# A change to a kernel

A Trainium2 kernel in raw Bass. Each change is traced through the code before it is run; then its result is given, and at the end why.

## The inputs

From the reference program:

~~~python
kernel_name = 'mk_prb_d2_jaxref_r8_0b889a'
~~~

The reference program's inputs, by name, type and shape:

~~~text
L0_attn_x: float32 [4, 512, 256]
L0_attn_Wz: float32 [256, 256]
L0_attn_bz: float32 [256]
L0_attn_Wn: float32 [256, 256]
L0_attn_bn: float32 [256]
L0_ffn_router_w: float32 [8, 256]
L0_ffn_gate_w: float32 [8, 256, 176]
L0_ffn_up_w: float32 [8, 256, 176]
L0_ffn_down_w: float32 [8, 176, 256]
L0_ffn_s_gate_w: float32 [256, 352]
L0_ffn_s_gate_b: float32 [352]
L0_ffn_s_up_w: float32 [256, 352]
L0_ffn_s_up_b: float32 [352]
L0_ffn_s_down_w: float32 [352, 256]
L0_ffn_s_down_b: float32 [256]
L1_attn_W_DKV_w: float32 [64, 256]
L1_attn_W_DKV_b: float32 [64]
L1_attn_W_UK_w: float32 [2048, 64]
L1_attn_W_UK_b: float32 [2048]
L1_attn_W_UV_w: float32 [2048, 64]
L1_attn_W_UV_b: float32 [2048]
L1_attn_W_KR_w: float32 [64, 128]
L1_attn_W_KR_b: float32 [64]
L1_attn_W_DQ_w: float32 [192, 256]
L1_attn_W_DQ_b: float32 [192]
L1_attn_W_UQ_w: float32 [2048, 192]
L1_attn_W_UQ_b: float32 [2048]
L1_attn_W_QR_w: float32 [64, 128]
L1_attn_W_QR_b: float32 [64]
L1_attn_W_O_w: float32 [256, 2048]
L1_attn_W_O_b: float32 [256]
L1_ffn_w_router: float32 [8, 256]
L1_ffn_wg: float32 [8, 640, 256]
L1_ffn_wu: float32 [8, 640, 256]
L1_ffn_wd: float32 [8, 256, 640]
L1_ffn_sg: float32 [2, 640, 256]
L1_ffn_su: float32 [2, 640, 256]
L1_ffn_sd: float32 [2, 256, 640]
~~~

## The kernel

This version passes the check below. Parts that the changes do not touch are left out, as marked.

~~~python
from contextlib import ExitStack
import concourse.bass as bass
from concourse import mybir
F32 = mybir.dt.float32
F32R = mybir.dt.float32r
I32 = mybir.dt.int32
U32 = mybir.dt.uint32
ALU = mybir.AluOpType
ACT = mybir.ActivationFunctionType
AX = mybir.AxisListType
P = 128
BATCH, SEQ, DIM = 4, 512, 256
TOKENS = BATCH * SEQ
NT = TOKENS // P
TPC = SEQ // P
KD = DIM // P
E = 8
TOPK = 2
MAX_TILES = (TOPK * TOKENS + E * (P - 1)) // P
# ... lines 20 to 25 stand in the diff
S0 = [128, 128, 96]
I1 = 640
C1 = 128
NSH = 2
def split_passes(a, b):
    return [(a[0], b[0]), (a[1], b[0]), (a[0], b[1])]
class Ctx:
    kept, phase = [], []
    def __init__(self, nc, stack):
        self.nc, self.stack = nc, stack
    def sb(self, name, shape, dt=F32):
        t = self.stack.enter_context(self.nc.sbuf_tensor(name, shape, dt))
        return t
    def sem(self, name):
        keep = name.startswith(("out_stored", "scattered", "gathered", "weights_in"))
        s = self.nc.alloc_semaphore(name=name)
        (self.kept if keep else self.phase).append(s)
        return s
def chain(engine, sem):
    count = [0]
    def link(ins):
        count[0] += 1
        ins.then_inc(sem, 1)
        engine.wait_ge(sem, count[0])
    return link
class NormRoute:
    def __init__(self, c, L):
        self.xn = c.sb(f"xn{L}", [P, NT, DIM])
        self.stats = c.sb(f"stats{L}", [P, NT, 6])
        self.mv = c.sb(f"mv{L}", [P, NT, 2])
        self.varp = c.sb(f"varp{L}", [P, NT])
        self.std = c.sb(f"std{L}", [P, NT])
        self.rstd = c.sb(f"rstd{L}", [P, NT])
        self.newton = c.sb(f"newton{L}", [P, NT])
        self.probs = c.sb(f"probs{L}", [P, NT, E])
        self.rexp = c.sb(f"rexp{L}", [P, NT, E])
        self.rmax = c.sb(f"rmax{L}", [P, NT])
        self.rden = c.sb(f"rden{L}", [P, NT])
        self.best = c.sb(f"best{L}", [P, TOPK, NT])
        self.besti = c.sb(f"besti{L}", [P, TOPK, NT])
        self.pick = c.sb(f"pick{L}", [P, TOPK, NT, E])
        self.cand = c.sb(f"cand{L}", [P, NT, E])
        self.mask = c.sb(f"mask{L}", [P, E, NT], F32R)
        self.tot = c.sb(f"tot{L}", [P, E, NT])
        self.rank = c.sb(f"rank{L}", [P, E, NT])
        self.cum = c.sb(f"cum{L}", [P, E, NT])
        self.slotf = c.sb(f"slotf{L}", [P, E, NT])
        self.over = c.sb(f"over{L}", [P, E, NT])
        self.ntile = c.sb(f"ntile{L}", [P, E])
        self.ctile = c.sb(f"ctile{L}", [P, E])
        self.base = c.sb(f"base{L}", [P, E])
        self.slotx = c.sb(f"slotx{L}", [P, TOPK, NT])
        self.tcmp = c.sb(f"tcmp{L}", [1, MAX_TILES, E - 1])
        self.teid = c.sb(f"teid{L}", [1, MAX_TILES])
# ... lines 80 to 103 left out
def norm_route_tensor(pe, G, n, ps):
    for g in range(PAIRS):
# ... lines 106 to 108 left out
        for k in range(KD):
            for j in range(2):
                last = pe.transpose(ps[:, g % 4, k * 256 + j * P:k * 256 + j * P + P],
                                    n.xn[:, 2 * g + j, k * P:(k + 1) * P], G.ident[:, :])
# ... lines 113 to 141 left out
def norm_route_vector(dve, G, n, ps, x, x_landed, softmax):
# ... lines 143 to 147 left out
    for t in range(NT):
        if x_landed is not None and t % TPC == 0:
            dve.wait_ge(x_landed[t // TPC], 16)
# ... lines 151 to 163 left out
    for t in range(NT):
        dve.tensor_scalar(n.xn[:, t, :], x[:, t, :], n.mv[:, t, 0:1], n.rstd[:, t:t + 1],
# ... lines 166 to 190 left out
    for r in range(TOPK):
# ... lines 192 to 205 left out
    for r in range(TOPK):
# ... lines 207 to 225 left out
    for r in range(TOPK):
# ... lines 227 to 230 left out
    link(dve.tensor_tensor(n.tcmp[:, :, :], G.tiota[:, :].unsqueeze(2).to_broadcast([1, MAX_TILES, E - 1]),
                           n.ctile[0:1, 0:E - 1].unsqueeze(1).to_broadcast([1, MAX_TILES, E - 1]), ALU.is_ge))
    link(dve.tensor_reduce(n.teid[:, :], n.tcmp[:, :, :], AX.X, ALU.add))
    dve.tensor_copy(G.eid[:, :], n.teid[:, :]).then_inc(n.eid_ready, 1)
def scatter_gpsimd(pool, G, n, sorted_x):
    for r in range(TOPK):
        pool.wait_ge(n.slots_ready, r + 1)
        for t in range(NT):
            pool.wait_ge(n.xn_ready, t + 1)
            pool.indirect_dma_start(sorted_x[:, :], bass.IndirectOffsetOnAxis(ap=G.slot[:, r, t:t + 1], axis=0),
                                    n.xn[:, t, :], None).then_inc(n.scattered, 16)
class Routed:
    def __init__(self, c, L, hidden, rows, banks):
        self.L, self.I, self.rows, self.n = L, hidden, rows, hidden // rows
# ... lines 245 to 263 left out
        self.y_up = c.sem(f"r{L}_y_up")
        self.y_stored = [c.sem(f"r{L}_y_stored{u}") for u in range(2)]
FIRST, LOOPS = 3, (MAX_TILES - 5) // 2
def tile_steps(engine, step):
    for k in range(FIRST):
        step(0, k)
    with engine.Fori(0, LOOPS) as i:
        step(i, FIRST)
        step(i, FIRST + 1)
    for t in range(FIRST + 2 * LOOPS, MAX_TILES):
        step(0, t)
def exists(i, k):
    return not isinstance(i, int) or 0 <= 2 * i + k < MAX_TILES
def rsync(sp, R, sorted_x, sorted_y, first):
# ... lines 278 to 283 left out
    def store(i, k):
        row = P * (2 * i + k)
        row = row if isinstance(i, int) else sp.snap(row)
        sp.wait_ge(R.y_up, 2 * i + (k + 1))
        sp.dma_start(sorted_y[bass.ds(row, P), :], R.y[:, k % 2, :]).then_inc(R.y_stored[k % 2], 16)
# ... lines 289 to 293 left out
    sp.wait_ge(first[0], first[1])
# ... lines 295 to 297 left out
    for t in range(MAX_TILES - 3, MAX_TILES):
        store(0, t)
    for u in range(2):
        sp.wait_ge(R.y_stored[u], 16 * ((MAX_TILES + 1 - u) // 2))
def rtensor(pe, G, R, W, ps, eid_ready, weights_landed):
# ... lines 303 to 313 left out
    def gate_up(i, k):
# ... lines 315 to 320 left out
        for b in range(R.banks):
            for d in range(KD):
                last = pe.matmul(ps[:, R.gates[k % 2] + b, 0:R.width], R.xT[:, k % 2, d * P:(d + 1) * P],
                                 W[:, bass.ds(at + (d * wide + b * R.width), R.width)],
# ... lines 325 to 334 left out
    def down(i, k):
# ... lines 336 to 338 left out
        if k >= 1:
            pe.wait_ge(R.y_up, 2 * i + k)
        for c in range(R.n):
            last = pe.matmul(ps[:, 7, 0:DIM], R.hT[:, k % 2, c * P:(c + 1) * P],
                             W[0:R.rows, bass.ds(at + (down0 + c * DIM), DIM)], start=(c == 0), stop=(c == R.n - 1))
# ... lines 344 to 361 left out
    down(0, MAX_TILES - 1)
def rscalar(act, R, ps):
# ... lines 364 to 368 left out
        act.wait_ge(R.gu_done, 2 * i + (k + 1))
        src = ps[:, R.gates[k % 2], 0:R.I] if R.banks == 1 else ps[:, 0:gw, 0:R.width]
        dst = R.silu[:, k % 2, :]
        dst = dst if R.banks == 1 else dst.rearrange("p (b w) -> p b w", b=gw)
        act.activation(dst, src, ACT.Silu).then_inc(R.silu_done, 1)
    def y_up(i, k):
        act.wait_ge(R.dn_done, 2 * i + (k + 1))
        if k >= 2:
            act.wait_ge(R.y_stored[k % 2], 16 * i + 16 * (k // 2))
        act.activation(R.y[:, k % 2, :], ps[:, 7, 0:DIM], ACT.Copy).then_inc(R.y_up, 1)
    def step(i, k):
        if exists(i, k + 2):
            x_up(i, k + 2)
        if R.banks > 1 and exists(i, k - 1):
            y_up(i, k - 1)
        if exists(i, k + 1):
            silu(i, k + 1)
        if R.banks == 1 and exists(i, k - 1):
            y_up(i, k - 1)
    x_up(0, 0)
    x_up(0, 1)
    silu(0, 0)
    tile_steps(act, step)
    y_up(0, MAX_TILES - 1)
def rvector(dve, R, ps):
    gw = R.banks // 2 if R.banks > 1 else 1
    def h(i, k):
        dve.wait_ge(R.silu_done, 2 * i + (k + 1))
        s = R.silu[:, k % 2, :]
        up = ps[:, R.gates[k % 2], R.I:2 * R.I] if R.banks == 1 else ps[:, gw:2 * gw, 0:R.width]
        dst, s = (R.h[:, :], s) if R.banks == 1 else (
            R.h[:, :].rearrange("p (b w) -> p b w", b=gw), s.rearrange("p (b w) -> p b w", b=gw))
        dve.tensor_tensor(dst, up, s, ALU.mult).then_inc(R.h_done, 1)
    def h_up(i, k):
        dve.wait_ge(R.h_tr, 2 * i + (k + 1))
        n = min(R.n, 4)
        if R.n > 4:
            dve.tensor_copy(R.hT[:, k % 2, 4 * P:R.n * P], ps[0:R.rows, 6, 0:(R.n - 4) * P])
        dve.tensor_copy(R.hT[:, k % 2, 0:n * P], ps[0:R.rows, 5, 0:n * P]).then_inc(R.h_up, 1)
    def step(i, k):
        h_up(i, k)
        if exists(i, k + 1):
            h(i, k + 1)
    h(0, 0)
    tile_steps(dve, step)
def gather_gpsimd(pool, G, R, sorted_y, first, second, gathered):
    for u in range(2):
        pool.wait_ge(R.y_stored[u], 16 * ((MAX_TILES + 1 - u) // 2))
    for t in range(NT):
        for r, dst in enumerate((first, second)):
# ... lines 419 to 427 stand in the diff
        dve.scalar_tensor_tensor(out=acc[:, t, :], in0=second[:, t, :], scalar=G.weight[:, 1, t:t + 1],
                                 in1=acc[:, t, :], op0=ALU.mult, op1=ALU.add).then_inc(summed, 1)
class LoopChain:
    def __init__(self, engine, sem, i, per):
        self.engine, self.sem, self.i, self.per, self.k = engine, sem, i, per, 0
    def __call__(self, ins):
        self.k += 1
        ins.then_inc(self.sem, 1)
        self.engine.wait_ge(self.sem, self.per * self.i + self.k)
    def close(self):
        assert self.k == self.per
def split_gpsimd(pool, raw, hi, lo, landed, steps, count):
    if landed is not None:
        pool.wait_ge(landed, 16)
    pool.tensor_copy(hi, raw).then_inc(steps, 1)
    pool.wait_ge(steps, count + 1)
    pool.tensor_tensor(lo, raw, hi, ALU.subtract).then_inc(steps, 1)
    return count + 2
def make_constants(nc, c, G):
    G.ident = c.sb("ident", [P, P])
    G.tri = c.sb("tri", [P, P])
    G.upper = c.sb("upper", [P, P], F32R)
    G.ones = c.sb("ones", [P, P], F32R)
    G.fones = c.sb("fones", [P, NT])
    G.zeros = c.sb("zeros", [P, DIM])
    G.eiota_i = c.sb("eiota_i", [P, NT, E], I32)
    G.eiota = c.sb("eiota", [P, NT, E])
    G.mult_i = c.sb("mult_i", [P, NT], I32)
    G.mult128 = c.sb("mult128", [P, NT])
    G.tiota_i = c.sb("tiota_i", [1, MAX_TILES], I32)
    G.tiota = c.sb("tiota", [1, MAX_TILES])
    G.weight = c.sb("weight", [P, TOPK, NT])
    G.slot = c.sb("slot", [P, TOPK, NT], U32)
    G.eid = c.sb("eid", [1, MAX_TILES], I32)
    filled, made = c.sem("filled"), c.sem("made")
    with nc.Block() as block:
        @block.gpsimd
        def _(pool):
            pool.memset(G.ident[:, :], 0.0).then_inc(filled, 1)
            pool.memset(G.tri[:, :], 1.0).then_inc(filled, 1)
            pool.memset(G.ones[:, :].bitcast(F32), 1.0).then_inc(filled, 1)
            pool.memset(G.fones[:, :], 1.0).then_inc(filled, 1)
            pool.memset(G.zeros[:, :], 0.0).then_inc(filled, 1)
            pool.iota(G.eiota_i[:, :, :], [[0, NT], [1, E]], base=0, channel_multiplier=0).then_inc(filled, 1)
            pool.iota(G.mult_i[:, :], [[P, NT]], base=0, channel_multiplier=0).then_inc(filled, 1)
            pool.iota(G.tiota_i[:, :], [[1, MAX_TILES]], base=0, channel_multiplier=0).then_inc(filled, 1)
            pool.wait_ge(filled, 8)
            pool.affine_select(out=G.ident[:, :], in_=G.ident[:, :], compare_op=ALU.not_equal, fill=1.0, base=0,
                               pattern=[[-1, P]], channel_multiplier=1).then_inc(made, 1)
            pool.affine_select(out=G.tri[:, :], in_=G.tri[:, :], compare_op=ALU.is_gt, fill=0.0, base=0,
                               pattern=[[1, P]], channel_multiplier=-1).then_inc(made, 1)
            pool.tensor_copy(G.eiota[:, :, :], G.eiota_i[:, :, :]).then_inc(made, 1)
            pool.tensor_copy(G.mult128[:, :], G.mult_i[:, :]).then_inc(made, 1)
            pool.tensor_copy(G.tiota[:, :], G.tiota_i[:, :]).then_inc(made, 1)
            pool.wait_ge(made, 5)
            pool.tensor_copy(G.upper[:, :], G.tri[:, :]).then_inc(made, 1)
            pool.wait_ge(made, 6)
def layer0(nc, G, ps, A, sorted_x, sorted_y, x_dram):
    with ExitStack() as stack:
        c = Ctx(nc, stack)
        n = NormRoute(c, 0)
# ... lines 489 to 494 stand in the diff
            (KD * (2 * DIM + 2 * SI0), KD * (2 * DIM + 2 * SI0) + len(S0) * DIM, len(S0))))
        z, keep, s = (raw[:, i * KD * SEQ:(i + 1) * KD * SEQ].rearrange("p (k c) -> p k c", k=KD) for i in range(3))
        gw_hi, gw_lo = (c.sb(f"gru_{s}", [P, KD, 2 * DIM], F32R) for s in ("hi", "lo"))
        gb, gbn, gb05 = c.sb("gru_b", [P, 4]), c.sb("gru_nb", [P, 2]), c.sb("gru_b05", [P, 2])
        su_hi, su_lo = (c.sb(f"sgu_{s}", [P, KD, 2 * SI0], F32R) for s in ("hi", "lo"))
        sd_hi, sd_lo = (c.sb(f"sd_{s}", [P, len(S0), DIM], F32R) for s in ("hi", "lo"))
        sb = c.sb("sgu_b", [P, 2 * len(S0)])
        db, db_hi, db_lo = (c.sb(f"db_{s}", [1, DIM], d) for s, d in (("w", F32), ("hi", F32R), ("lo", F32R)))
        h = c.sb("gru_h", [P, KD, SEQ])
        hf = c.sb("sh_h", [P, len(S0), SEQ])
        hs_hi, hs_lo = (c.sb(f"sh_{s}", [P, len(S0), SEQ], F32R) for s in ("hi", "lo"))
        x_landed = [c.sem(f"x_landed{i}") for i in range(BATCH)]
        (gw_in, gb_in, su_in, sd_in, sb_in, db_in, experts_in, zeroed, wsplit, gru_free, gru_mm, gates_done, gru_chain,
         gru_h, gate_done, up_done, silu_done, hf_done, hhi_done, hs_split, htr_done, down_done, bias_ready, summed) = (
            c.sem(f"{s}_0") for s in ("gw_in", "gb_in", "su_in", "sd_in", "sb_in", "db_in", "experts_in", "zeroed", "wsplit",
                              "gru_free", "gru_mm", "gates_done", "gru_chain", "gru_h", "gate_done", "up_done",
                              "silu_done", "hf_done", "hhi_done", "hs_split", "htr_done", "down_done", "bias_ready",
                              "summed"))
        gathered = [c.sem(f"gathered0_{g}") for g in range(BATCH)]
        GATE, UP = [6, 4, 6], [7, 5, 7]
        acc_flat = G.acc[:, :, :].rearrange("p t d -> p (t d)")
        x_flat = x[:, :, :].rearrange("p t d -> p (t d)")
        ps_flat = ps[:, :, :].rearrange("p b c -> p (b c)")
        CHUNK = TPC * DIM
        with nc.Block() as block:
            @block.sync
            def _(sp):
                for i in range(BATCH):
                    sp.dma_start(x[:, i * TPC:(i + 1) * TPC, :],
                                 x_dram[i * SEQ:(i + 1) * SEQ, :].rearrange("(t p) d -> p t d", p=P)
                                 ).then_inc(x_landed[i], 16)
                sp.dma_start(n.rw[:, :, :], A["L0_router"]).then_inc(n.rw_landed, 16)
                sp.dma_start(gw[:, :, :], A["gru_w"]).then_inc(gw_in, 16)
                sp.dma_start(gb[:, :], A["gru_b"]).then_inc(gb_in, 16)
                sp.dma_start(su[:, :, :], A["s0_gu"]).then_inc(su_in, 16)
                sp.dma_start(sd[:, :, :], A["s0_d"]).then_inc(sd_in, 16)
                sp.dma_start(sb[:, :], A["s0_b"]).then_inc(sb_in, 16)
                sp.dma_start(db[:, :], A["s0_db"]).then_inc(db_in, 16)
                sp.dma_start(sorted_x.rearrange("(p a) d -> p a d", p=P),
                             G.zeros[:, :].unsqueeze(1).to_broadcast([P, MAX_TILES, DIM])).then_inc(zeroed, 16)
                sp.dma_start(W[:, :], A["e0"]).then_inc(experts_in, 16)
                rsync(sp, R, sorted_x, sorted_y, (n.scattered, 16 * TOPK * NT))
            @block.gpsimd
            def _(pool):
                k = split_gpsimd(pool, gw[:, :, :], gw_hi[:, :, :], gw_lo[:, :, :], gw_in, wsplit, 0)
                k = split_gpsimd(pool, su[:, :, :], su_hi[:, :, :], su_lo[:, :, :], su_in, wsplit, k)
                k = split_gpsimd(pool, sd[:, :, :], sd_hi[:, :, :], sd_lo[:, :, :], sd_in, wsplit, k)
# ... lines 542 to 553 stand in the diff
                            w2 = [w[:, k, m * P:(m + 1) * P] for w in (gw_hi, gw_lo)]
                            x2 = [a[:, k, bass.ds(SEQ * i, SEQ)] for a in (G.xT_hi, G.xT_lo)]
                            for q, (a, b) in enumerate(split_passes(w2, x2)):
                                last = pe.matmul(ps[:, m, :], a, b, start=(k == 0 and q == 0),
                                                 stop=(k == KD - 1 and q == 2))
                        last.then_inc(gru_mm, 1)
                    for ci, rows in enumerate(S0):
                        if ci == 2:
                            pe.wait_ge(hf_done, 3 * i + 1)
                        for part, bank, done in ((0, GATE[ci], gate_done), (SI0, UP[ci], up_done)):
                            for k in range(KD):
                                w2 = [w[:, k, part + ci * P:part + ci * P + rows] for w in (su_hi, su_lo)]
                                x2 = [a[:, k, bass.ds(SEQ * i, SEQ)] for a in (G.xT_hi, G.xT_lo)]
                                for q, (a, b) in enumerate(split_passes(w2, x2)):
                                    last = pe.matmul(ps[0:rows, bank, :], a, b, start=(k == 0 and q == 0),
                                                     stop=(k == KD - 1 and q == 2))
                            last.then_inc(done, 1)
                    pe.wait_ge(gru_h, 2 * i + 2)
                    pe.wait_ge(hf_done, 3 * i + 2)
                    for j in range(TPC):
                        for e in range(KD):
                            last = pe.transpose(ps[:, 4 + j // 2, (j % 2) * DIM + e * P:(j % 2) * DIM + (e + 1) * P],
                                                h[:, e, j * P:(j + 1) * P], G.ident[:, :])
                    last.then_inc(htr_done, 1)
                    pe.wait_ge(hs_split, 3 * i + 3)
                    for j in range(TPC):
                        out = ps[:, j // 2, (j % 2) * DIM:(j % 2 + 1) * DIM]
                        pe.matmul(out, G.ones[0:1, :], db_hi[:, :], start=True, stop=False)
                        pe.matmul(out, G.ones[0:1, :], db_lo[:, :], start=False, stop=False)
                        for ci, rows in enumerate(S0):
                            h2 = [a[0:rows, ci, j * P:(j + 1) * P] for a in (hs_hi, hs_lo)]
                            w2 = [w[0:rows, ci, :] for w in (sd_hi, sd_lo)]
# ... lines 586 to 600 stand in the diff
                                       ).then_inc(gates_done, 1)
                        act.activation(keep[:, e, :], ps[:, e, :], ACT.Sigmoid, bias=gbn[:, e:e + 1], scale=-1.0
                                       ).then_inc(gates_done, 1)
                    for e in range(KD):
                        act.wait_ge(gru_mm, 4 * i + (e + 3))
                        act.activation(s[:, e, :], ps[:, KD + e, :], ACT.Sigmoid, bias=gb[:, KD + e:KD + e + 1]
                                       ).then_inc(gates_done, 1)
                    def silu(ci):
                        rows = S0[ci]
                        act.wait_ge(gate_done, 3 * i + (ci + 1))
                        act.activation(hf[0:rows, ci, :], ps[0:rows, GATE[ci], :], ACT.Silu,
                                       bias=sb[0:rows, ci:ci + 1]).then_inc(silu_done, 1)
                    def round_h(ci):
                        rows = S0[ci]
                        act.wait_ge(hf_done, 3 * i + (ci + 1))
                        act.activation(hs_hi[0:rows, ci, :], hf[0:rows, ci, :], ACT.Copy).then_inc(hhi_done, 1)
                    silu(0)
                    silu(1)
                    round_h(0)
# ... lines 620 to 626 stand in the diff
                norm_route_vector(dve, G, n, ps, x, x_landed, True)
                dve.wait_ge(gb_in, 16)
                dve.wait_ge(sb_in, 16)
# ... lines 630 to 636 stand in the diff
                        link(dve.scalar_tensor_tensor(out=s[:, e, :], in0=ps[:, KD + e, :], scalar=gb05[:, e:e + 1],
                                                      in1=s[:, e, :], op0=ALU.add, op1=ALU.max))
                        link(dve.tensor_tensor(z[:, e, :], z[:, e, :], s[:, e, :], ALU.mult))
                        dve.tensor_tensor_scan(h[:, e, :], keep[:, e, :], z[:, e, :], 0.5, ALU.mult,
                                               ALU.add).then_inc(gru_h, 1)
                    def shared(ci):
                        rows = S0[ci]
                        dve.wait_ge(up_done, 3 * i + (ci + 1))
                        dve.wait_ge(silu_done, 3 * i + (ci + 1))
                        dve.scalar_tensor_tensor(out=hf[0:rows, ci, :], in0=ps[0:rows, UP[ci], :],
                                                 scalar=sb[0:rows, 3 + ci:4 + ci], in1=hf[0:rows, ci, :],
                                                 op0=ALU.add, op1=ALU.mult).then_inc(hf_done, 1)
                    def rest(ci):
                        rows = S0[ci]
                        dve.wait_ge(hhi_done, 3 * i + (ci + 1))
                        dve.tensor_tensor(hs_lo[0:rows, ci, :], hf[0:rows, ci, :], hs_hi[0:rows, ci, :],
                                          ALU.subtract).then_inc(hs_split, 1)
                    gru(0)
                    shared(0)
                    gru(1)
                    shared(1)
                    rest(0)
                    shared(2)
                    rest(1)
                    rest(2)
                    dve.wait_ge(htr_done, i + 1)
                    link(dve.tensor_tensor(acc_flat[:, bass.ds(CHUNK * i, CHUNK)], ps_flat[:, 4 * 512:6 * 512],
                                           x_flat[:, bass.ds(CHUNK * i, CHUNK)], ALU.add))
                    dve.wait_ge(down_done, i + 1)
# ... lines 666 to 674 stand in the diff
        n = NormRoute(c, 1)
        NC = I1 // C1
        wide, down0, stride = 2 * I1, KD * 2 * I1, KD * 2 * I1 + NC * DIM
        raw = c.sb("s1_raw", [P, stride])
        w_hi, w_lo = c.sb("s1_hi", [P, stride], F32R), c.sb("s1_lo", [P, stride], F32R)
        hf = c.sb("s1_h", [P, 2, SEQ])
        hs_hi, hs_lo = c.sb("s1_hs_hi", [P, NC, SEQ], F32R), c.sb("s1_hs_lo", [P, NC, SEQ], F32R)
        (raw_in, wsplit, round_done, up_done, gate_done, silu_done, hf_done, hhi_done, hs_split, down_done,
         acc_free) = (c.sem(f"{s}_1") for s in (
             "raw_in", "wsplit", "round_done", "up_done", "gate_done", "silu_done", "hf_done",
             "hhi_done", "hs_split", "down_done", "acc_free"))
        half = stride // 2
        with nc.Block() as block:
            @block.sync
            def _(sp):
                sp.dma_start(n.rw[:, :, :], A["L1_router"]).then_inc(n.rw_landed, 16)
                sp.dma_start(raw[:, :], A["s1"][:, 0, :]).then_inc(raw_in, 16)
                sp.wait_ge(wsplit, 2)
                sp.dma_start(raw[:, :], A["s1"][:, 1, :]).then_inc(raw_in, 16)
            @block.gpsimd
            def _(pool):
                split_gpsimd(pool, raw[:, :], w_hi[:, :], w_lo[:, :], raw_in, wsplit, 0)
                scatter_gpsimd(pool, G, n, sorted_x)
                pool.wait_ge(n.scattered, 16 * TOPK * NT)
            def down(pe, i, ci):
                if ci == 0:
                    pe.wait_ge(acc_free, i + 1)
                pe.wait_ge(hs_split, NC * i + (ci + 1))
                for t in range(TPC):
                    h2 = [a[:, ci, t * P:(t + 1) * P] for a in (hs_hi, hs_lo)]
                    w2 = [w[:, down0 + ci * DIM:down0 + (ci + 1) * DIM] for w in (w_hi, w_lo)]
                    for q, (a, b) in enumerate(split_passes(h2, w2)):
                        last = pe.matmul(ps[:, 4 + t, 0:DIM], a, b, start=(ci == 0 and q == 0),
                                         stop=(ci == NC - 1 and q == 2))
                return last
            @block.tensor
            def _(pe):
                norm_route_tensor(pe, G, n, ps)
                for j in range(NSH):
                    pe.wait_ge(wsplit, 2 + 2 * j)
                    with pe.Fori(j * BATCH, (j + 1) * BATCH) as i:
                        for ci in range(NC):
                            pe.wait_ge(hf_done, NC * i + (ci + 1))
                            for part, bank, done in ((0, 2 * (ci % 2), gate_done), (I1, 2 * (ci % 2) + 1, up_done)):
                                for k in range(KD):
                                    at = k * wide + part + ci * P
                                    w2 = [w[:, at:at + P] for w in (w_hi, w_lo)]
                                    x2 = [a[:, k, bass.ds(SEQ * i - SEQ * BATCH * j, SEQ)]
                                          for a in (G.xT_hi, G.xT_lo)]
                                    for q, (a, b) in enumerate(split_passes(w2, x2)):
# ... lines 725 to 731 left out
                pe.wait_ge(acc_free, NSH * BATCH + 1)
            @block.scalar
            def _(act):
                norm_route_scalar(act, G, n, ps, False)
                for j in range(NSH):
                    if j > 0:
                        act.wait_ge(down_done, j * BATCH)
# ... lines 739 to 741 left out
                    with act.Fori(j * BATCH, (j + 1) * BATCH) as i:
# ... lines 743 to 757 left out
            def _(dve):
                dve.sem_inc(acc_free, 1)
                dve.sem_inc(hf_done, 2)
                norm_route_vector(dve, G, n, ps, G.acc, None, False)
                for j in range(NSH):
# ... lines 763 to 769 left out
                    with dve.Fori(j * BATCH, (j + 1) * BATCH) as i:
# ... lines 771 to 785 left out
                        tiles = G.acc[:, bass.ds(TPC * i - TPC * BATCH * j, TPC), :]
                        dve.tensor_tensor(tiles, ps[:, 4:8, 0:DIM], tiles, ALU.add).then_inc(acc_free, 1)
def layer1_routed(nc, G, ps, A, sorted_x, sorted_y, W):
    with ExitStack() as stack:
        c = Ctx(nc, stack)
        R = Routed(c, 1, I1, C1, 4)
        weights_in, ready = c.sem("weights_in"), c.sem("ready")
        with nc.Block() as block:
            @block.sync
            def _(sp):
                rsync(sp, R, sorted_x, sorted_y, (ready, 1))
            @block.gpsimd
            def _(pool):
                pool.sem_inc(ready, 1)
                for e in range(E):
                    pool.dma_start(W[:, e * R.stride:(e + 1) * R.stride],
# ... lines 802 to 804 left out
            def _(pe):
                rtensor(pe, G, R, W, ps, ready, weights_in)
# ... lines 807 to 818 left out
def attention(nc, G, ps, A, sorted_y, out_dram, stored):
    with ExitStack() as stack:
# ... lines 821 to 829 left out
        with ExitStack() as first:
            f = Ctx(nc, first)
# ... lines 832 to 842 left out
        v1 = c.sb("v1", [P, TPC, P], F32R)
        v0 = c.sb("v0", [P, TPC, P], F32R)
        qb = c.sb("qb", [P, NT, HEADS])
        G.U = (U_hi, U_lo)
        project_latents(nc, G, ps, cq, ckv, vall, v1, v0, qb, onesrow, obias, (dq_hi, dq_lo), (dk_hi, dk_lo), dq_b, dk_b)
        attend(nc, c, G, ps, sorted_y, out_dram, stored, (N_hi, N_lo), M, cq, ckv, vall, v1, v0, qb)
# ... lines 849 to 933 left out
def project_latents(nc, G, ps, cq, ckv, vall, v1, v0, qb, onesrow, obias, dq, dk, dq_b, dk_b):
    with ExitStack() as stack:
# ... lines 936 to 943 left out
        with nc.Block() as block:
            @block.tensor
            def _(pe):
                pe.matmul(ps[:, 4, 0:DIM], onesrow[:, :], obias[:, :], start=True, stop=True).then_inc(ob_mm, 1)
                for b in range(BATCH + 1):
                    if b < BATCH:
# ... lines 950 to 964 left out
                    if b >= 1:
                        a, bank = b - 1, 4 * ((b - 1) % 2)
                        pe.wait_ge(ckv_lo, a + 1)
                        for part in range(2):
                            for t in range(TPC):
# ... lines 970 to 975 left out
                        for t in range(TPC):
# ... lines 977 to 984 left out
            def _(act):
                act.wait_ge(ob_mm, 1)
                act.activation(obias_all[:, :], ps[:, 4, 0:DIM], ACT.Copy).then_inc(ob_up, 1)
                for b in range(BATCH + 1):
                    if b < BATCH:
# ... lines 990 to 997 left out
                    if b >= 1:
                        a, bank = b - 1, 4 * ((b - 1) % 2)
                        act.wait_ge(tr_mm, 2 * a + 1)
                        act.activation(vall[:, 0, a * TPC:(a + 1) * TPC, :],
                                       ps[:, bank + 3, :].rearrange("p (t c) -> p t c", t=TPC)[:, :, 0:KVC], ACT.Copy
                                       ).then_inc(vall_hi, 1)
            @block.vector
            def _(dve):
                for b in range(BATCH + 1):
                    if b < BATCH:
# ... lines 1008 to 1017 left out
                    if b >= 1:
                        a, bank = b - 1, 4 * ((b - 1) % 2)
                        dve.wait_ge(tr_mm, 2 * a + 2)
                        dve.tensor_copy(vall[:, 1, a * TPC:(a + 1) * TPC, :],
                                        ps[:, bank + 2, :].rearrange("p (t c) -> p t c", t=TPC)[:, :, 0:KVC]
                                        ).then_inc(vall_lo, 1)
                        dve.wait_ge(qb_mm, b)
                        dve.tensor_copy(qb[:, a * TPC:(a + 1) * TPC, :],
                                        ps[:, bank, 0:TPC * HEADS].rearrange("p (t h) -> p t h", t=TPC)
                                        ).then_inc(qb_up, 1)
            @block.gpsimd
            def _(pool):
# ... lines 1030 to 1033 left out
                for b in range(BATCH):
# ... lines 1035 to 1038 left out
                    tiles = G.acc[:, b * TPC:(b + 1) * TPC, :]
                    pool.tensor_tensor(tiles, tiles, obias_all[:, :].unsqueeze(1).to_broadcast([P, TPC, DIM]), ALU.add
                                       ).then_inc(ob_add, 1)
                    pool.wait_ge(ob_add, b + 1)
def attend(nc, c, G, ps, sorted_y, out_dram, stored, N, M, cq, ckv, vall, v1, v0, qb):
    ckc = [c.sb(f"ckc_{s}", [P, SEQ], F32R) for s in ("hi", "lo")]
    qs = c.sb("qs", [P, 4, SEQ], F32R)
    mx, full, shift = c.sb("mx", [P, TPC]), c.sb("full", [P, TPC]), c.sb("shift", [P, 2, TPC])
    diag = c.sb("diag", [P, 2, TPC, P], F32R)
# ... lines 1048 to 1051 left out
    index, wfix = c.sb("index", [P, TOPK, TPC], U32), c.sb("wfix", [P, TOPK, TPC])
    rows = c.sb("rows", [P, TOPK, TPC, DIM])
    (ckc_hi, ckc_lo, v1_up, v0_up, qp_mm, q_hi, q_lo, mx_mm, mx_done, full_done, shift_done, diag_done, st_mm,
     exps, lo_a, lo_b, pv_mm, drained, inverted, normed, op_mm, oadd, fixed, gathered, summed) = (
         c.sem(f"{s}_at") for s in (
             "ckc_hi", "ckc_lo", "v1_up", "v0_up", "qp_mm", "q_hi", "q_lo", "mx_mm", "mx_done", "full_done",
             "shift_done", "diag_done", "st_mm", "exps", "lo_a", "lo_b", "pv_mm", "drained", "inverted", "normed",
             "op_mm", "oadd", "fixed", "gathered", "summed"))
# ... lines 1060 to 1062 left out
    ROUTED = TOPK * TPC
    def heads(b, h):
        return HEADS * b + h
    def sequences(engine, step, tail):
        for s in range(LEAD):
            step(0, s, False)
        with engine.Fori(0, BATCH - 1) as b:
            for s in range(LEAD, HEADS + LEAD):
                step(b, s, False)
        for s in range(LEAD, HEADS + 1):
            step(BATCH - 1, s, True)
        tail(BATCH - 1)
# ... lines 1075 to 1080 left out
    with nc.Block() as block:
        @block.sync
        def _(sp):
            for b in range(BATCH):
                sp.wait_ge(oadd, 2 * b + 2)
                sp.dma_start(out_dram.rearrange("(t p) d -> p t d", p=P)[:, b * TPC:(b + 1) * TPC, :],
                             G.acc[:, b * TPC:(b + 1) * TPC, :]).then_inc(stored, 16)
            sp.wait_ge(stored, 16 * BATCH)
        @block.gpsimd
        def _(pool):
            def make_diag(b, h):
                pool.wait_ge(shift_done, heads(b, h + 1))
                pool.tensor_tensor(diag[:, h % 2, :, :], G.ident[:, :].unsqueeze(1).to_broadcast([P, TPC, P]),
                                   shift[:, h % 2, :].unsqueeze(2).to_broadcast([P, TPC, P]), ALU.mult
# ... lines 1095 to 1101 left out
            def step(b, s, last):
                k = s % HEADS
                if k == 0 and s < HEADS or s == HEADS and not last:
                    here = b + s // HEADS
                    if s == HEADS:
                        pool.wait_ge(summed, ROUTED * b + ROUTED)
                    pool.tensor_copy(index[:, :, :], G.slot[:, :, bass.ds(TPC * here, TPC)]).then_inc(fixed, 1)
                    pool.tensor_copy(wfix[:, :, :], G.weight[:, :, bass.ds(TPC * here, TPC)]).then_inc(fixed, 1)
# ... lines 1110 to 1112 left out
                if k < ROUTED and not (last and s >= HEADS):
                    r, j = k % TOPK, k // TOPK
                    pool.indirect_dma_start(rows[:, r, j, :], None, sorted_y[:, :],
                                            bass.IndirectOffsetOnAxis(ap=index[:, r, j:j + 1], axis=0)
                                            ).then_inc(gathered, 16)
# ... lines 1118 to 1135 left out
        def _(pe):
            def q_proj(b, p, first=False):
                if not first:
# ... lines 1139 to 1149 left out
            def maxima(b, h, half, first=False):
                if half == 0:
                    pe.wait_ge(q_lo, heads(b, h + 1))
                if not first:
# ... lines 1154 to 1159 left out
            def scores(b, h, half, first=False):
# ... lines 1161 to 1165 left out
                if not first:
# ... lines 1167 to 1174 left out
            def values(b, h, half, first=False):
                if half == 0:
                    if not first:
# ... lines 1178 to 1182 left out
                for i in range(HALF):
# ... lines 1184 to 1186 left out
                    for q, (u, v) in enumerate(((v1, p_hi), (v1, p_lo), (v0, p_hi))):
                        done = pe.matmul(ps[:, PVB, :], u[:, t, :], v[:, half, cols],
                                         start=(t == 0 and q == 0), stop=(t == TPC - 1 and q == 2))
# ... lines 1190 to 1202 left out
            def step(b, s, last):
                here, more, first = not (last and s >= HEADS), not (last and s + 1 >= HEADS), begins(b) and s == 0
                if more:
                    maxima(b, s + 1, 0)
                if not first:
                    values(b, s - 1, 0, begins(b) and s == 1)
                if here:
                    scores(b, s, 0, first)
                if more:
                    maxima(b, s + 1, 1)
                if not first:
# ... lines 1214 to 1216 left out
                if here:
                    scores(b, s, 1, first)
# ... lines 1219 to 1231 left out
        def _(act):
# ... lines 1233 to 1240 left out
            def fix_values(here):
                act.activation(v1[:, :, 0:KVC], vall[:, 0, bass.ds(TPC * here, TPC), :].bitcast(F32), ACT.Copy
# ... lines 1243 to 1274 left out
                    q_up(b, (s + 3) // 2)
            q_up(0, 0)
            q_up(0, 1)
            fix_keys(0)
            fix_values(0)
            sequences(act, step, nothing)
        @block.vector
        def _(dve):
            def q_rest(b, p):
                for r in range(2):
                    h = 2 * p + r
                    dve.wait_ge(q_hi, heads(b, h + 1))
                    dve.tensor_tensor(qs[KVC:P, h % 4, :], ps[r * KVC:(r + 1) * KVC, QB, :],
                                      qs[0:KVC, h % 4, :], ALU.subtract).then_inc(q_lo, 1)
            def fix_keys(here):
                dve.tensor_copy(ckc[1][:, :], ckv[1][:, bass.ds(SEQ * here, SEQ)]).then_inc(ckc_lo, 1)
            def fix_values(here):
                dve.tensor_copy(v0[:, :, 0:KVC], vall[:, 1, bass.ds(TPC * here, TPC), :]).then_inc(v0_up, 1)
            def row_max(b, h, half):
                dve.wait_ge(mx_mm, 2 * HEADS * b + (2 * h + half + 1))
                dve.tensor_reduce(mx[:, 2 * half:2 * half + 2], ps[:, 0:2, :], AX.X, ALU.max).then_inc(mx_done, 1)
            def row_shift(b, h):
                bias = qb[:, bass.ds(TPC * (b + h // HEADS), TPC), h % HEADS]
                dve.wait_ge(mx_done, 2 * HEADS * b + (2 * h + 2))
                dve.tensor_tensor(full[:, :], mx[:, :], bias, ALU.add).then_inc(full_done, 1)
                dve.wait_ge(full_done, heads(b, h + 1))
                dve.tensor_tensor(shift[:, h % 2, :], bias, full[:, :], ALU.subtract).then_inc(shift_done, 1)
            def invert(b, s):
                p, half = normalised(s)
                dve.wait_ge(drained, 2 * HEADS * b + 4 * (p + 1))
                part = den[:, p % 2, half * HC:(half + 1) * HC]
                dve.reciprocal(part, part).then_inc(inverted, 1)
            def add_output(b, half):
                dve.wait_ge(op_mm, 2 * b + (half + 1))
                dve.wait_ge(summed, ROUTED * b + ROUTED)
                tiles = G.acc[:, bass.ds(TPC * b + 2 * half, 2), :].rearrange("p t d -> p (t d)")
                dve.tensor_tensor(tiles, ps[:, QB, :], tiles, ALU.add).then_inc(oadd, 1)
            def add_routed(b, k):
                r, j = k % TOPK, k // TOPK
                tile = G.acc[:, bass.ds(TPC * b + j, 1), :].rearrange("p a d -> p (a d)")
                dve.wait_ge(gathered, 16 * ROUTED * b + 16 * ROUTED)
                if r > 0:
                    dve.wait_ge(summed, ROUTED * b + k)
                dve.scalar_tensor_tensor(out=tile, in0=rows[:, r, j, :], scalar=wfix[:, r, j:j + 1], in1=tile,
                                         op0=ALU.mult, op1=ALU.add).then_inc(summed, 1)
            def step(b, s, last):
                here, more = not (last and s >= HEADS), not (last and s + 1 >= HEADS)
                if more:
                    row_max(b, s + 1, 0)
                if s == HEADS + 3:
# ... lines 1325 to 1331 stand in the diff
                    row_shift(b, s + 1)
                if s == HEADS and not last:
                    dve.wait_ge(pv_mm, heads(b, HEADS))
                    fix_values(b + 1)
# ... lines 1336 to 1341 stand in the diff
                if s == HEADS + 3:
                    add_output(b, 1)
                if ROUTED <= s < 2 * ROUTED:
                    add_routed(b, s - ROUTED)
            def tail(b):
                invert(b, HEADS + 1)
                invert(b, HEADS + 2)
                add_output(b, 0)
                add_output(b, 1)
            q_rest(0, 0)
            q_rest(0, 1)
            fix_keys(0)
            fix_values(0)
            row_max(0, 0, 0)
            row_max(0, 0, 1)
            row_shift(0, 0)
            sequences(dve, step, tail)
def program(nc, A, x_dram, out_dram):
    sorted_x = nc.dram_tensor("sorted_x", (SLOTS, DIM), F32, kind="Internal").ap()
    sorted_y = nc.dram_tensor("sorted_y", (SLOTS, DIM), F32, kind="Internal").ap()
    class G:
        pass
    with ExitStack() as stack:
        Ctx.kept, Ctx.phase = [], []
        c = Ctx(nc, stack)
        ps = stack.enter_context(nc.psum_tensor("ps", [P, 8, 512], F32))
        stored = c.sem("out_stored")
        G.acc = c.sb("acc", [P, NT, DIM])
        G.xT_hi = c.sb("xT_hi", [P, KD, TOKENS], F32R)
        G.xT_lo = c.sb("xT_lo", [P, KD, TOKENS], F32R)
        make_constants(nc, c, G)
        layer0(nc, G, ps, A, sorted_x, sorted_y, x_dram)
        layer1_shared(nc, G, ps, A, sorted_x)
        stride1 = KD * 2 * I1 + (I1 // C1) * DIM
        with nc.sbuf_tensor("experts1", [P, E * stride1], F32) as W:
            layer1_routed(nc, G, ps, A, sorted_x, sorted_y, W)
        nc.clear_and_free_semaphores(Ctx.phase)
        nc.all_engine_barrier()
        attention(nc, G, ps, A, sorted_y, out_dram, stored)
def kernel(**inputs):
    import numpy as np
    import concourse.bacc as bacc
    from concourse.bass_utils import run_bass_kernel_spmd
    a = {k: np.asarray(v) for k, v in inputs.items()}
    def rows(w, p=P):
        return w.reshape(-1, p, w.shape[-1]).transpose(1, 0, 2)
    def cols(v):
        out = np.zeros((-(-v.size // P), P), v.dtype)
        out.reshape(-1)[:v.size] = v
        return out.T
# ... lines 1392 to 1441 left out
    return r.results[0]["out"].reshape(BATCH, SEQ, DIM)
~~~

## The check

Each version is built for the chip and then run in the instruction-level simulator with its race detector on. The run must end, and the outputs must be finite and agree with the reference within bounds. A version can fail by a data race, a semaphore race, a deadlock, NaN or inf, wrong values, a read of memory that it has not written, or a refusal by the build. The simulator fills memory that was never written with NaN and refuses most reads of bytes that still belong to an earlier tile. The race detector takes semaphore waits and drains, with what follows from them, as order. Queue order serves between TensorE's matmuls and transposes, except in the row-tile case below; on another engine it does not order a compute instruction's write after an earlier compute instruction's read, whatever the distance. It also counts as data races, when nothing orders them, two engines on one PSUM bank and 32-partition quadrant, reads included; two matmuls from different row tiles of one tiling mode into one bank and quadrant; and two Pool instructions in which different Q7 cores both read or both write the same 16 partitions, the cores being counted from each operand's start partition. A wait on an engine's compute instruction covers its earlier compute instructions. Most reads of SBUF or PSUM bytes last written under another tensor's name are refused, padding included.

## Change 1, to the kernel above

~~~diff
--- before.py
+++ after.py
@@ -20,6 +20,7 @@
 SLOTS = MAX_TILES * P
 EPS = 1e-5
 PAIRS = NT // 2
+EARLY = BATCH // 2
 I0 = 176
 C0 = 88
 SI0 = 352
@@ -419,9 +420,10 @@
             pool.indirect_dma_start(dst[:, t, :], None, sorted_y[:, :],
                                     bass.IndirectOffsetOnAxis(ap=G.slot[:, r, t:t + 1], axis=0)
                                     ).then_inc(gathered[t // TPC], 16)
-def combine_vector(dve, G, acc, first, second, gathered, summed):
-    for t in range(NT):
-        dve.wait_ge(gathered[t // TPC], 16 * TOPK * TPC)
+def combine_vector(dve, G, acc, first, second, gathered, summed, added, g):
+    dve.wait_ge(gathered[g], 16 * TOPK * TPC)
+    dve.wait_ge(added, g + 2)
+    for t in range(g * TPC, (g + 1) * TPC):
         dve.scalar_tensor_tensor(out=acc[:, t, :], in0=first[:, t, :], scalar=G.weight[:, 0, t:t + 1],
                                  in1=acc[:, t, :], op0=ALU.mult, op1=ALU.add).then_inc(summed, 1)
         dve.wait_ge(summed, 2 * t + 1)
@@ -489,6 +491,7 @@
         R = Routed(c, 0, I0, C0, 1)
         x = c.sb("x", [P, NT, DIM])
         W = c.sb("experts0", [P, E * R.stride])
+        first, second = n.xn, W[:, 0:NT * DIM].rearrange("p (t d) -> p t d", d=DIM)
         raw = c.sb("raw", [P, KD * (2 * DIM + 2 * SI0) + len(S0) * DIM])
         gw, su, sd = (raw[:, a:b].rearrange("p (k c) -> p k c", k=k) for a, b, k in (
             (0, KD * 2 * DIM, KD), (KD * 2 * DIM, KD * (2 * DIM + 2 * SI0), KD),
@@ -542,12 +545,12 @@
                 k = split_gpsimd(pool, db[:, :], db_hi[:, :], db_lo[:, :], db_in, wsplit, k)
                 pool.wait_ge(zeroed, 16)
                 scatter_gpsimd(pool, G, n, sorted_x)
-                gather_gpsimd(pool, G, R, sorted_y, n.xn, x, gathered)
+                gather_gpsimd(pool, G, R, sorted_y, first, second, gathered)
             @block.tensor
             def _(pe):
                 norm_route_tensor(pe, G, n, ps)
                 pe.wait_ge(wsplit, 8)
-                with pe.Fori(0, BATCH) as i:
+                def sequence(i):
                     pe.wait_ge(gru_free, i + 1)
                     for m in range(4):
                         for k in range(KD):
@@ -586,15 +589,20 @@
                             for q, (a, b) in enumerate(split_passes(h2, w2)):
                                 last = pe.matmul(out, a, b, start=False, stop=(ci == 2 and q == 2))
                     last.then_inc(down_done, 1)
-                pe.wait_ge(gru_free, BATCH + 1)
+                with pe.Fori(0, EARLY) as i:
+                    sequence(i)
+                pe.wait_ge(gru_free, EARLY + 1)
                 pe.wait_ge(experts_in, 16)
                 rtensor(pe, G, R, W, ps, n.eid_ready, None)
+                pe.wait_ge(R.y_up, MAX_TILES)
+                for i in range(EARLY, BATCH):
+                    sequence(i)
             @block.scalar
             def _(act):
                 norm_route_scalar(act, G, n, ps, True)
                 act.wait_ge(bias_ready, 2)
                 act.wait_ge(sb_in, 16)
-                with act.Fori(0, BATCH) as i:
+                def sequence(i):
                     for e in range(KD):
                         act.wait_ge(gru_mm, 4 * i + (e + 1))
                         act.activation(z[:, e, :], ps[:, e, :], ACT.Sigmoid, bias=gb[:, e:e + 1]
@@ -620,7 +628,11 @@
                     silu(2)
                     round_h(1)
                     round_h(2)
+                with act.Fori(0, EARLY) as i:
+                    sequence(i)
                 rscalar(act, R, ps)
+                for i in range(EARLY, BATCH):
+                    sequence(i)
             @block.vector
             def _(dve):
                 dve.sem_inc(gru_free, 1)
@@ -630,7 +642,7 @@
                 dve.tensor_scalar(gbn[:, :], gb[:, 0:2], -1.0, None, ALU.mult).then_inc(bias_ready, 1)
                 dve.tensor_scalar(gb05[:, :], gb[:, 2:4], 0.5, None, ALU.add).then_inc(bias_ready, 1)
                 dve.wait_ge(bias_ready, 2)
-                with dve.Fori(0, BATCH) as i:
+                def sequence(i):
                     link = LoopChain(dve, gru_chain, i, 5)
                     def gru(e):
                         dve.wait_ge(gates_done, 6 * i + (5 + e))
@@ -666,9 +678,14 @@
                     dve.tensor_tensor(acc_flat[:, bass.ds(CHUNK * i, CHUNK)], ps_flat[:, 0:2 * 512],
                                       acc_flat[:, bass.ds(CHUNK * i, CHUNK)], ALU.add).then_inc(gru_free, 1)
                     link.close()
+                with dve.Fori(0, EARLY) as i:
+                    sequence(i)
                 rvector(dve, R, ps)
-                dve.wait_ge(gru_free, BATCH + 1)
-                combine_vector(dve, G, G.acc, n.xn, x, gathered, summed)
+                sequence(EARLY)
+                combine_vector(dve, G, G.acc, first, second, gathered, summed, gru_free, 0)
+                sequence(EARLY + 1)
+                for g in range(1, BATCH):
+                    combine_vector(dve, G, G.acc, first, second, gathered, summed, gru_free, g)
 def layer1_shared(nc, G, ps, A, sorted_x):
     with ExitStack() as stack:
         c = Ctx(nc, stack)
@@ -1325,7 +1342,7 @@
                     add_output(b, 0)
                 if s % 2 == 0 and s > 0 and not (last and (s + 2) // 2 >= HP):
                     q_rest(b, (s + 2) // 2)
-                if s >= 3:
+                if s >= 3 and s % 2 == 1:
                     invert(b, s)
                 if more:
                     row_max(b, s + 1, 1)
@@ -1336,6 +1353,8 @@
                 if here:
                     dve.wait_ge(exps, 4 * HEADS * b + (4 * s + 2))
                     dve.tensor_tensor(p_lo[:, 0, :], pf[:, 0, :], p_hi[:, 0, :], ALU.subtract).then_inc(lo_a, 1)
+                if s >= 3 and s % 2 == 0:
+                    invert(b, s)
                 if s == HEADS - 1 and not last:
                     dve.wait_ge(st_mm, 2 * HEADS * b + 2 * HEADS)
                     fix_keys(b + 1)
~~~

### Trace

1. Hunks in order.
 - EARLY = 2, a constant.
 - `combine_vector` now handles one group g and takes `added` (passed as `gru_free`). It touches `gathered[g]`, `summed` and acc tiles 4g to 4g+3.
 - `first` is `n.xn`. `second` is a view of the first 4096 columns of `W` (tensor "experts0"), where it was `x`. The gather writes both.
 - PE, ACT and DVE of layer 0: the body of the BATCH loop becomes `sequence(i)`. It runs as `Fori(0, EARLY)`, then the routed expert code, then unrolled for i = 2, 3. Touched: all eight PSUM banks, `gru_free`, `R.y_up`, and every per-sequence semaphore.
 - DVE: combine group 0 runs between sequences 2 and 3, groups 1 to 3 at the end.
 - Attention DVE: `invert` for even s moves after the first `p_lo` subtraction. It touches `den`, `drained` and `inverted`.

2. Sizes of the new view. The routed stride follows KD*2*I + n*DIM, as `stride1` spells out for layer 1. For I0 = 176 and n = 2 that is 704 + 512 = 1216 columns, and E of them make 9728. NT*DIM = 4096 fits. `W` is made with the default dtype F32, as `sorted_y` is, so the gather needs no cast. `second[:, t, :]` is [128, 256], step 1, at column 256t. No new allocation is made.

3. Can the gather overwrite expert weights while PE still reads them? `gather_gpsimd` waits on `R.y_stored[u]` for 16*((40-u)//2), which is 320 and 304 with MAX_TILES = 5112//128 = 39 (20 even tiles, 19 odd). Each store follows `sp.wait_ge(R.y_up, ...)`. ACT's `y_up` follows `act.wait_ge(R.dn_done, ...)`, and the last down matmul precedes that. The Trainium skill's TensorE page states that MATMULs complete in program order, so every earlier reader of `W` is covered. The late `sequence` matmuls read gw, su and sd splits, not `W`. The bytes that combine reads were written under `W`'s own name by the gather, and `gathered[g]` at 16*2*4 = 128 is the full count of its eight DMAs. This closes.

4. `n.xn` as `first`: its scatter readers end before `sp.wait_ge(first[0], first[1])` with 16*TOPK*NT, and the stores that the gather waits on come after that. `x` now stays intact, which the late `x_flat[:, bass.ds(CHUNK * i, CHUNK)]` read needs. The late sequences take activations from `G.xT_hi/lo`, not from `n.xn`.

5. PSUM handover into the routed part. PE waits `gru_free` ≥ 3. DVE supplies 1 at the start, 2 after i = 0 and 3 after i = 1; the third comes from the instruction that last reads banks 0 and 1. That instruction followed `down_done` 2, which followed `hs_split`, `hhi_done` and `hf_done`. So ACT's reads of the gate banks in i = 1 are behind it too.

6. PSUM handover back. Is every routed read finished when sequence 2 writes banks 0 to 3? PE waits `R.y_up` ≥ 39. The steps give `y_up` for tiles 0 to 37 and the final `y_up(0, MAX_TILES - 1)` gives the 39th, so the value is reachable and exact. ACT's last bank 7 read is the one that increments. DVE's last reads of banks 5 and of the up columns end in `h_up` of tile 38, whose hT feeds the final down matmuls and so comes before `dn_done` 39. Part of `down`'s waits is left out, but the hT operand must be ordered there for the unchanged code as well. ACT's `x_up` and `silu` reads precede its last `y_up` on that queue, and a wait covers the earlier instructions. No bank conflict remains.

7. Late counts, i = 2. PE: `gru_free` ≥ 3 (met), `hf_done` ≥ 7 and 8, `gru_h` ≥ 6, `hs_split` ≥ 9. ACT: `gru_mm` ≥ 9 to 12, with 8 supplied before. DVE: `gates_done` ≥ 17 and 18 (12 before, six per sequence), `htr_done` ≥ 3, `down_done` ≥ 3. LoopChain waits 10 + k; two `gru` calls of two links plus one acc link make 5, so `close` holds. For i = 3, PE needs `gru_free` ≥ 4 from DVE's sequence 2. The routed phase touches none of these counters. `bass.ds(SEQ * i, SEQ)` with an int i is a form already used at `attend`'s BATCH-1 tail.

8. Can the new orders deadlock? DVE runs `rvector`, sequence 2, combine 0, sequence 3. ACT runs `rscalar`, then 2, 3. PE runs `rtensor`, waits for y_up, then 2, 3. The final `y_up` needs only routed work and stores from SP. Combine 0 needs `gathered[0]`, from Pool, which needs only SP's stores; no DVE instruction after `rvector` lies in that path. PE's sequence 3 waits on `gru_free` 4, incremented before combine 0 in DVE order. No cycle.

9. Buffers reused across i. ACT's write of z for i = 2 waits `gru_mm` 9, hence PE's `gru_free` 3, hence DVE's scan of i = 1. For hf and hs the same chain goes through `gate_done` and `hf_done`. R's own buffers are separate tensors.

10. combine: `dve.wait_ge(added, g + 2)`: for g = 0, seq 0 made `gru_free` 2; for g = 3 the value is 5, supplied by sequence 3. All increments come from DVE in order, so each wait covers the acc write of chunk g. The t-th pair waits `summed` ≥ 2t+1 between its two operations; t runs globally 0 to 15, so the counts stay continuous over the four calls. Sequence 3 writes acc tiles 12 to 15, disjoint from group 0's tiles 0 to 3.

11. Dropped `pe.wait_ge(gru_free, BATCH + 1)`: PE no longer waits for the last DVE reads within the block. Its last matmuls are still waited on by DVE through `down_done` 4. What separates this block from layer 1 is the Block's exit. DVE's last combine instruction has no wait after it in either version, and its `W`/xn bytes pass to layer 1's buffers across that exit alone. The PSUM reads are weaker cases than that, since DVE waits `gru_free` 5 itself before reaching the exit.

12. Attention, even s. Same count: every s ≥ 3 still calls `invert` exactly once, and `tail` is unchanged. It sits outside `if here`, so s = HEADS in the last batch still runs it. Within a step `row_max`, `row_shift`, the `p_lo` subtraction and, at s = HEADS, `fix_values` touch mx, full, shift, p_lo and v0, not `den`, so no data order changes on DVE.

13. Can the delayed `inverted` deadlock? At even s it now follows `dve.wait_ge(exps, 4 * HEADS * b + (4 * s + 2))`. That needs `scores(b, s, 0)`, preceded in PE's step s by `maxima(b, s + 1, 0)` and `values(b, s - 1, 0, ...)`, and diag of head s, whose shift comes from DVE's step s-1. A cycle would need a consumer of this `inverted` ahead of those. The consumers' lines are left out. The original place already followed `row_max(b, s + 1, 0)`, which needs PE inside step s, so PE's previous steps could not have depended on it. `den` is doubled by `p % 2`, which gives the drain a pair of slack. Printed lines show no cycle, though a Pool step that normalises ahead of a needed `make_diag` cannot be excluded.

14. Weighing. The riskiest new access is the gather into `W`, closed by `pool.wait_ge(R.y_stored[u], ...)`; next is PE's return to banks 0 to 7, closed by `pe.wait_ge(R.y_up, MAX_TILES)`. The residual doubt is the unseen consumer of `inverted`, a possible hang. The forecast is a pass.

Verdict before the run: it passes the check (chance of passing: 82 in 100).

### Result

The version passed the check.

## Why change 1 passed

A near version failed with a data race:

~~~text
PsumBankConflict: PSUM bank conflict (core 0): PE WRITE(ps) and the earlier Activation READ(ps) both use PSUM bank 7, partitions 0-31, and nothing orders them: the earlier instruction is Activation instruction #151 and engine PE is only synchronized with Activation instructions through #150.
Prior Instruction I-1564 : ACT Activation wait:S[r0_y_stored0]>=304 out=[dt.float32@y0_set:[[512, 128], [1, 256]]] in=[dt.float32@ps_set+3584:[[4096, 128], [1, 256]], 0, 1, 0] func=ActivationFunctionType.Copy  update:S[r0_y_up]++1
[cut]
~~~

From that version to this one:

~~~diff
--- before.py
+++ after.py
@@ -595,4 +595,5 @@
                 pe.wait_ge(experts_in, 16)
                 rtensor(pe, G, R, W, ps, n.eid_ready, None)
+                pe.wait_ge(R.y_up, MAX_TILES)
                 for i in range(EARLY, BATCH):
                     sequence(i)
~~~

The place most easily broken is PSUM bank 7 as PE goes from `rtensor` to `sequence(2)`. The last routed tile, 38, is accumulated in `ps[:, 7, 0:DIM]` and read by ACT's final `y_up(0, MAX_TILES - 1)`. `sequence` writes bank 7 again, since `UP = [7, 5, 7]`. Its own gate, `pe.wait_ge(gru_free, i + 1)`, wants 3 at i = 2, already met before the routed part.

In `down`, PE waits `pe.wait_ge(R.y_up, 2 * i + k)`, 38 for the last tile. That covers tile 37's read only. `pe.wait_ge(R.y_up, MAX_TILES)` raises it to 39 and covers tile 38's.

The near version lacks that line alone. Its message names ACT's read at `ps_set+3584` (7 × 512), with a wait of 304 = 16 × (38 // 2) on `r0_y_stored0`: tile 38. PE was synchronized through #150, tile 37's `y_up` by ACT's order, and not #151. The PE write is cut; likely it is the first `UP[0]` matmul of `sequence(2)`.

The deciding rule, in the message and the Trainium skill's PSUM page, is that two engines must be ordered on one bank and quadrant. Before the change, no PE work followed `rtensor` in this block.

On a chip. No chip run of this version is shown, and a pass in the simulator leaves that open.

The trace in hindsight. Step 6 decided it: `R.y_up` at 39 is reachable and exact, and it covers ACT's last bank 7 read; the near version's race confirms that this wait is needed. Recounted and right: 39 tiles, 320 and 304, 9728 columns, five links, `gru_free` 2 to 5. Step 6 leaned on unprinted lines of `down` and `x_up`, step 11 on what the Block's exit orders, and steps 12 and 13 on the unprinted consumers of `inverted`. In the simulator the pass settles the doubt about a hang in step 13 and the Block's exit in step 11.

To carry over. When further matmuls are placed after a software-pipelined phase that shares PSUM banks, check that PE waits for the last tile's reader: the pipeline's own waits may cover only the tile before it.
